# A change to a kernel

A Trainium2 kernel in raw Bass. Each change is traced through the code before it is run; then its result is given, and at the end why.

## The inputs

The reference program's inputs, by name, type and shape:

~~~text
x: float32 [4, 512, 256]
ctx_1024: float32 [4, 512, 256]
L0_ffn_rms_w: float32 [256]
L0_ffn_gate_w: float32 [8, 256]
L0_ffn_W1: float32 [8, 256, 1024]
L0_ffn_b1: float32 [8, 1024]
L0_ffn_W2: float32 [8, 1024, 256]
L0_ffn_b2: float32 [8, 256]
L1_xattn_Wq: float32 [256, 256]
L1_xattn_bq: float32 [256]
L1_xattn_Wk: float32 [256, 256]
L1_xattn_bk: float32 [256]
L1_xattn_Wv: float32 [256, 256]
L1_xattn_bv: float32 [256]
L1_xattn_Wo: float32 [256, 256]
L1_xattn_bo: float32 [256]
L1_ffn_gate_w: float32 [256, 8]
L1_ffn_w1: float32 [8, 256, 1024]
L1_ffn_w2: float32 [8, 1024, 256]
~~~

## The kernel

This version passes the check below. Parts that the changes do not touch are left out, as marked.

~~~python
from contextlib import ExitStack
import concourse.bass as bass
from concourse import mybir
ALU = mybir.AluOpType
ACT = mybir.ActivationFunctionType
AX = mybir.AxisListType
F32 = mybir.dt.float32
F32R = mybir.dt.float32r
BF16 = mybir.dt.bfloat16
I32 = mybir.dt.int32
U32 = mybir.dt.uint32
P = 128
B, T, D = 4, 512, 256
H, HD = 16, 16
E, F = 8, 1024
NT = B * T // P
TB = T // P
DC = D // P
FC = F // P
HG = 4
NG = H // HG
SLOTS = B * NG
STEPS = SLOTS * TB
VW = 32
PAIR = 2
HALF_P = P // 2
QK_ROWS = 3 * HD
BIAS_ROWS = 4
MAX_ROWS = 2 * PAIR
AHEAD = 8
SEL_TILES = B * T // P + E - 1
# ... lines 32 to 38 left out
        self.eng, self.sem, self.n = eng, sem, 0
# ... lines 40 to 55 left out
    for _ in range(3):
# ... lines 57 to 59 left out
class Memory:
# ... lines 61 to 67 stand in the diff
        for n in range(n_pieces.get(job[0], 1)):
            pieces.setdefault((t, pos), []).append((job, n))
            if n + 1 < n_pieces.get(job[0], 1):
                t, pos = (t, 1) if pos == 0 else (t + 1, 0)
        ended.setdefault((t, pos), []).append(job)
    for s in range(SLOTS):
        put(("m", s), 4 * s - 4)
    if layer == 0:
        first = [("q", 0), ("q", 1)]
        q_at = {i: (-6, -4)[i % 2] if i < 4 else 16 * (i // 2) - (26, 22)[i % 2] for i in range(2, 2 * B)}
# ... lines 78 to 91 stand in the diff
        for b in range(B):
# ... lines 93 to 99 left out
    steps = range(-AHEAD, STEPS + 12)
    index = {}
    for job in first + [job for t in steps for pos in range(2) for job, n in pieces.get((t, pos), []) if n == 0]:
        index[job] = len(index)
# ... lines 104 to 109 left out
        for half in range(2):
# ... lines 111 to 115 left out
def attention(nc, m, layer, dram):
    first, pieces, ended, steps, index, q_at = attention_schedule(layer)
# ... lines 118 to 120 left out
    M_ROWS = QK_ROWS + n_bias
    S_ROWS = M_ROWS + MAX_ROWS
    NV = 2 if layer == 0 else B
    with ExitStack() as ctx:
        def sb(name, shape, dt):
            return ctx.enter_context(nc.sbuf_tensor(f"a{layer}_{name}", shape, dt))
        def sem(name):
            return m.ctx.enter_context(nc.semaphore(f"a{layer}_{name}"))
        ka = sb("ka", [P, 2, NG, PAIR, T], F32R)
# ... lines 130 to 138 stand in the diff
        neg_max = sb("neg_max", [P, 2, TB, 2, 2, PAIR], F32R)
# ... lines 140 to 145 left out
        rstd = sb("rstd", [P, NT], F32)
# ... lines 147 to 152 stand in the diff
            sin_t = sb("sin_t", [P, T], F32)
            turn_a = sb("turn_a", [P, 2, DC, 2 * P], F32)
# ... lines 155 to 177 stand in the diff
        xn_ready = sem("xn_ready")
        misc_full = sem("misc_full")
        misc_free = sem("misc_free")
# ... lines 181 to 186 left out
        v_ready = sem("v_ready")
        pv_done = sem("pv_done")
# ... lines 189 to 191 left out
        pool_chain = sem("pool_chain")
# ... lines 193 to 200 stand in the diff
        channels = "(c p) t -> p c t"
# ... lines 202 to 207 stand in the diff
        def store_keys(eng, b):
            for r, part in enumerate((0, 0, 1)):
                eng.dma_start(k_scr[b, r].rearrange(channels, p=P), kst[:, part].bitcast(F32)).then_inc(k_stored if b else k_first, 16)
# ... lines 211 to 219 left out
        def split_keys(eng, chain, b):
            keys_free(eng, b)
            chain.link(eng.tensor_copy(kst[:, 0], kf[:]))
            eng.tensor_tensor(kst[:, 1], kf[:], kst[:, 0].bitcast(F32), ALU.subtract).then_inc(k_ready, 1)
        def rotated_keys(eng, chain, b):
            eng.wait_ge(ctx_in[b % 2], 16 * n_ctx * (b // 2 + 1))
            if b:
                eng.wait_ge(k_ready, b)
            eng.tensor_tensor(kf[:], ctx_t[:, b % 2], cos_t[:].unsqueeze(1).to_broadcast([P, DC, T]), ALU.mult)
            eng.tensor_tensor(kf2[:, 0], ctx_t[:, b % 2, 1], sin_t[:], ALU.mult)
            chain.link(eng.tensor_tensor(kf2[:, 1], ctx_t[:, b % 2, 0], sin_t[:], ALU.mult))
            eng.tensor_tensor(kf[:, 0], kf[:, 0], kf2[:, 0], ALU.subtract)
            chain.link(eng.tensor_tensor(kf[:, 1], kf[:, 1], kf2[:, 1], ALU.add))
            split_keys(eng, chain, b)
        def split_queries(eng, chain, i):
# ... lines 235 to 249 left out
            eng.tensor_tensor(qst[:, j, 1], q, qst[:, j, 0].bitcast(F32), ALU.subtract).then_inc(q_ready, 1)
        with nc.Block() as block:
# ... lines 252 to 288 stand in the diff
                    if b >= 2:
                        sp.wait_ge(st_full, 8 * (s - 2 * NG + 1))
                    for par in range(2):
                        rows = slice(par * HALF_P + M_ROWS, par * HALF_P + S_ROWS)
                        sp.dma_start(qa[rows, b % 2, g].bitcast(F32),
                                     max_t[MAX_ROWS * par:MAX_ROWS * (par + 1), s % 2].bitcast(F32).unsqueeze(1).to_broadcast([MAX_ROWS, PAIR, T])).then_inc(max_in[s % 2], 16)
                if layer == 0:
# ... lines 296 to 298 left out
                    sp.dma_start(cos_t[:], dram["cos_t"]).then_inc(consts_in, 16)
                    sp.dma_start(sin_t[:], dram["sin_t"]).then_inc(consts_in, 16)
                    sp.dma_start(ctx_v[:, 0], dram["ctx"][0].rearrange("p (j d) -> p j d", j=TB)).then_inc(ctx_in[0], 16)
                    for b in range(1, B):
                        load_x(b)
# ... lines 304 to 329 stand in the diff
                        for part in range(2):
# ... lines 331 to 336 left out
            def _(pool):
# ... lines 338 to 352 left out
                def queries(i):
                    split_queries(pool, chain, i)
                    if i >= 2:
# ... lines 356 to 394 stand in the diff
                            if t == max(16 * b - 33, -AHEAD):
# ... lines 396 to 398 left out
                    for pos in range(2):
# ... lines 400 to 409 stand in the diff
                                pool.wait_ge(misc_free, index[job] + 1)
                                xs = x[:, TB * b:TB * (b + 1), g * HG * HD:(g + 1) * HG * HD]
                                pool.tensor_tensor(xs, xs, att[:, s % 2], ALU.add).then_inc(att_added, 1)
                    if layer == 1:
# ... lines 414 to 419 stand in the diff
            def _(pe):
                def job_m(job, n):
# ... lines 422 to 427 left out
                def job_o(job, n):
                    s = job[1]
                    pe.wait_ge(out_copied, s + 1)
                    for qt in range(TB):
                        ins = pe.transpose(misc[:, qt * P:(qt + 1) * P], out_sb[:, s % 2, qt * P:(qt + 1) * P], m.ident[:])
# ... lines 433 to 461 stand in the diff
                    for qt in range(TB):
                        ins = pe.transpose(misc[:, qt * P:(qt + 1) * P], att[:, qt, c * P:(c + 1) * P], m.ident[:])
                    return ins
                def job_a(job, jj):
                    _, b, half = job
                    qt = 2 * half + jj
                    pe.wait_ge(misc_free, index["at", b, 1] + 1)
# ... lines 469 to 479 stand in the diff
                        ins.then_inc(misc_full, 1)
                def take_unit(kind, n):
                    at = place[kind, n]
# ... lines 483 to 486 left out
                def maxima_scores(n):
# ... lines 488 to 490 left out
                    p, qt = w // TB, w % TB
# ... lines 492 to 498 stand in the diff
                        ins = pe.matmul(to[:, par], qa[rows, b % 2, g, p, qt * P:(qt + 1) * P], ka[rows, b % 2, g, p], start=True, stop=True)
# ... lines 500 to 513 left out
                def weigh(t, half):
# ... lines 515 to 518 left out
                    cols = slice(half * T // 2, (half + 1) * T // 2)
# ... lines 520 to 526 stand in the diff
                                pe.wait_ge(out_copied, s)
# ... lines 528 to 530 left out
                    if half == 1:
# ... lines 532 to 541 stand in the diff
                        scores(2 * t + half)
# ... lines 543 to 547 left out
            def _(act):
                def act_job(job):
                    if job[0] in ("o", "a"):
                        return
                    act.wait_ge(misc_full, index[job] + 1)
                    if job[0] == "m":
                        s = job[1]
                        if s >= 2:
# ... lines 556 to 588 stand in the diff
                        k = 2 * i + j
                        to, of = xn[:, i % 2, j], x[:, k]
                        if layer == 0:
# ... lines 592 to 605 stand in the diff
                            normed(i)
# ... lines 607 to 622 left out
            def _(dve):
                chain = Counter(dve, dve_chain)
                def added(b):
                    dve.wait_ge(x_in[b], 16)
                    y = probs[:].rearrange("p a h t -> p (a h t)")
                    for i in range(TB * b, TB * (b + 1)):
                        ins = dve.scalar_tensor_tensor(x[:, i], y[:, D * i:D * (i + 1)], m.score[:, i:i + 1], x[:, i], ALU.mult, ALU.add)
                    chain.link(ins)
                def tile_stats(b0, b1):
                    tiles = range(TB * b0, TB * b1)
                    cols = slice(TB * b0, TB * b1)
                    for i in tiles:
                        if layer == 0:
                            dve.wait_ge(x_in[i // TB], 16)
                        ins = dve.bn_stats(stats[:, i], x[:, i])
                    chain.link(ins)
                    for i in tiles:
                        ins = dve.bn_aggr(mv[:, i], stats[:, i])
                    chain.link(ins)
                    rsqrt(dve, chain, rstd[:, cols], mv[:, cols, 1], [z[:, cols] for z in tmp], 1.0, LN_EPS)
                    dve.scalar_tensor_tensor(neg_mean[:, cols], mv[:, cols, 0], -1.0, rstd[:, cols], ALU.mult, ALU.mult).then_inc(stats_done, 1)
# ... lines 644 to 683 left out
                if layer == 0:
                    dve.wait_ge(consts_in, 16 * n_const)
# ... lines 686 to 700 stand in the diff
        def sem(name):
            return m.ctx.enter_context(nc.semaphore(f"e0_{name}"))
        x = m.x
        xn = sb("xn", [P, NT, D], F32)
        xnt = sb("xnt", [P, 4, DC, 2, P], F32)
# ... lines 706 to 709 left out
        steps = sb("steps", [P, NT], F32)
        before = sb("before", [P, E, E], F32)
# ... lines 712 to 744 left out
        high = sb("high", [P, SEL_TILES], F32)
# ... lines 746 to 750 left out
        xs = sb("xs", [P, 2, D], F32)
# ... lines 752 to 757 stand in the diff
        xl_ready = sem("xl_ready")
        xt_full = sem("xt_full")
        xt_copied = sem("xt_copied")
# ... lines 761 to 777 left out
# ... lines 778 to 783 stand in the diff
        with nc.Block() as block:
            @block.sync
            def _(sp):
                for dst, src in consts:
                    sp.dma_start(dst[:], dram[src]).then_inc(consts_in, 16)
# ... lines 789 to 794 stand in the diff
# ... lines 795 to 799 left out
# ... lines 800 to 805 stand in the diff
            def _(pool):
# ... lines 807 to 816 left out
                for n in range(n_tiles):
                    gather(n + 2)
                    pool.wait_ge(y_copied, n + 1)
# ... lines 820 to 830 stand in the diff
# ... lines 831 to 841 left out
            def _(pe):
# ... lines 843 to 849 stand in the diff
                        if r >= 4:
                            pe.wait_ge(xt_copied, r - 3)
# ... lines 852 to 859 left out
                    pe.wait_ge(xt_copied, r - 1)
                    for j in range(2):
                        i = 2 * (r - 2) + j
# ... lines 863 to 870 stand in the diff
                              onehot_b[:, i:i + 1].to_broadcast([P, NT - 1 - i, E]), start=(i == 0), stop=False, skip_group_check=True)
                pe.matmul(m.ps_misc[:, 0:NT * E], upper_b[:], flat, start=False, stop=True, skip_group_check=True)
# ... lines 873 to 879 stand in the diff
                ins.then_inc(table_full, 1)
                def turn(k):
# ... lines 882 to 888 stand in the diff
                def turn_of_loop(it, ks=range(2)):
                    for k in ks:
# ... lines 891 to 906 left out
                        for fc in range(FC):
                            if fc % 4 == 0:
                                pe.wait_ge(hid_ready, 8 * n + 4 + fc)
                            ins = pe.matmul(m.ps_max[:, k, 0:D], hid[:, k, fc], wts[:, k, w1_cols + fc * D:w1_cols + (fc + 1) * D], start=(fc == 0), stop=(fc == FC - 1))
# ... lines 911 to 916 stand in the diff
# ... lines 917 to 997 left out
def moe_top_k(nc, m, dram):
    with ExitStack() as ctx:
        def sb(name, shape, dt):
            return ctx.enter_context(nc.sbuf_tensor(f"e1_{name}", shape, dt))
        def sem(name):
            return m.ctx.enter_context(nc.semaphore(f"e1_{name}"))
# ... lines 1004 to 1009 left out
        xn = sb("xn", [P, NT, D], F32)
        xnt = sb("xnt", [P, 4, 2, DC, P], F32)
# ... lines 1012 to 1023 left out
        rows = sb("rows", [PICKS, 2, T // 2], F32)
# ... lines 1025 to 1028 left out
        first = sb("first", [P, NE], F32)
# ... lines 1030 to 1040 left out
        consts_in = sem("consts_in")
# ... lines 1042 to 1046 left out
        xt_copied = sem("xt_copied")
# ... lines 1048 to 1077 left out
        with nc.Block() as block:
# ... lines 1079 to 1162 left out
                def keep_awake(n):
                    for _ in range(n):
                        pe.matmul(m.ps_st[:, 3, 0:P], m.ident[:], m.ident[:], start=True, stop=True)
# ... lines 1166 to 1235 left out
            def _(dve):
# ... lines 1237 to 1312 left out
                for b in range(B):
# ... lines 1314 to 1317 left out
                    dve.tensor_tensor(x[:, TB * b:TB * (b + 1)], x[:, TB * b:TB * (b + 1)], half_b[:, b % 2], ALU.add).then_inc(out_ready, 1)
# ... lines 1319 to 1324 stand in the diff
    m.ps_ring = ctx.enter_context(nc.psum_tensor("ps_ring", [P, 6, 512], F32))
    m.ps_max = m.ps_ring[:, 0:2]
    m.ps_st = m.ps_ring[:, 2:6]
    m.ps_out = ctx.enter_context(nc.psum_tensor("ps_out", [P, 512], F32))
    m.ps_misc = ctx.enter_context(nc.psum_tensor("ps_misc", [P, 512], F32))
    m.ident_in = ctx.enter_context(nc.semaphore("ident_in"))
    for name, shape in (("q_scr", (B, 3, D, T)), ("k_scr", (B, 3, D, T)),
                        ("ys", (B * T + SEL_TILES * P, D)), ("xl", (B * T, D)), ("acc", (B * T, D))):
        dram[name] = nc.dram_tensor(f"scratch_{name}", shape, F32).ap()
# ... lines 1334 to 1337 left out
        _, stages = setup(nc, ctx, dram)
# ... lines 1339 to 1351 left out
    bias = (scaled[:, None] * np.arange(T, dtype=f)[None]).reshape(NG, PAIR, 2, T).transpose(2, 0, 1, 3).astype(f)
# ... lines 1353 to 1374 left out
def laid_out(np, i):
    chunks = lambda w: np.ascontiguousarray(w.reshape(DC, P, -1).transpose(1, 0, 2))
    ctx = np.asarray(i["ctx_1024"])
    turned = np.arange(D).reshape(H // 2, 2, HD).transpose(2, 1, 0).reshape(D)
    ctx_t = ctx.transpose(0, 2, 1)[:, turned].reshape(B, DC, P, T).transpose(0, 2, 1, 3).reshape(B, P, DC * T)
    tiled = lambda a: np.ascontiguousarray(a.reshape(B, TB, P, D).transpose(0, 2, 1, 3).reshape(B, P, TB * D))
    rep = lambda v: np.ascontiguousarray(np.broadcast_to(v, (P, v.shape[-1])))
# ... lines 1382 to 1387 left out
    return {
# ... lines 1389 to 1392 left out
# ... lines 1393 to 1399 stand in the diff
def kernel(**inputs):
# ... lines 1401 to 1405 left out
    arrays, dram = {}, {}
    for name, a in {**laid_out(np, inputs), **shape_constants(np)}.items():
        arrays[f"in_{name}"] = a
        dram[name] = nc.dram_tensor(f"in_{name}", a.shape, _mybir.dt.from_np(a.dtype), kind="ExternalInput").ap()
    dram["out"] = nc.dram_tensor("out_x", (B, T, D), F32, kind="ExternalOutput").ap()
    program(nc, dram)
    return run(nc, [arrays], core_ids=[0]).results[0]["out_x"]
~~~

## The check

Each version is built for the chip and then run in the instruction-level simulator with its race detector on. The run must end, and the outputs must be finite and agree with the reference within bounds. A version can fail by a data race, a semaphore race, a deadlock, NaN or inf, wrong values, a read of memory that it has not written, or a refusal by the build. The simulator fills memory that was never written with NaN and refuses most reads of bytes that still belong to an earlier tile.

## Change 1, to the kernel above

~~~diff
--- before.py
+++ after.py
@@ -61,7 +61,7 @@
     pass
 def attention_schedule(layer):
     pieces, ended = {}, {}
-    n_pieces = {"k": 2, "v": 2, "a": 2}
+    n_pieces = {"a": 2}
     if layer == 1:
         n_pieces["q"] = 2
     def put(job, t, pos=1):
@@ -78,14 +78,11 @@
         for i, t in q_at.items():
             put(("q", i), t)
     else:
-        first = [("k", 0, 0), ("k", 0, 1), ("v", 0, 0), ("v", 0, 1), ("k", 1, 0), ("k", 1, 1)]
-        first += [("qt", 0), ("qt", 1), ("q", 0), ("q", 1), ("v", 1, 0), ("v", 1, 1), ("k", 2, 0), ("k", 2, 1)]
+        first = [("qt", 0), ("qt", 1), ("q", 0), ("q", 1)]
         q_at = {i: (-7, -5)[i % 2] if i < 4 else 16 * (i // 2) - (30, 26)[i % 2] for i in range(2, 2 * B)}
         for i, t in q_at.items():
             put(("qt", i), t)
             put(("q", i), t + 1, 0)
-        for n, job in enumerate((("v", 2, 0), ("v", 2, 1), ("k", 3, 0), ("k", 3, 1), ("v", 3, 0), ("v", 3, 1))):
-            put(job, (-2, 1, 5, 9, 10, 13)[n], 0)
     for s in range(SLOTS):
         put(("o", s), 4 * s + 7)
     if layer == 1:
@@ -130,9 +127,6 @@
         qa = sb("qa", [P, 2, NG, PAIR, T], F32R)
         probs = sb("probs", [P, 3, HG, T], F32)
         vaug = sb("vaug", [P, NV, TB, H, VW], F32)
-        ctx_t = sb("ctx_t", [P, 2, DC, T], F32)
-        kf = sb("kf", [P, DC, T], F32)
-        kst = sb("kst", [P, 2, DC, T], F32R)
         qx = sb("qx", [P, 2, DC, 2 * P], F32)
         qst = sb("qst", [P, 2, 2, DC, 2 * P], F32R)
         xn = sb("xn", [P, 2, 2, D], F32)
@@ -147,6 +141,9 @@
         neg_mean = sb("neg_mean", [P, NT], F32)
         tmp = [sb(f"tmp{i}", [P, NT], F32) for i in range(2)]
         if layer == 0:
+            ctx_t = sb("ctx_t", [P, 2, DC, T], F32)
+            kf = sb("kf", [P, DC, T], F32)
+            kst = sb("kst", [P, 2, DC, T], F32R)
             ctx_v = sb("ctx_v", [P, 2, TB, D], F32)
             kf2 = sb("kf2", [P, DC, T], F32)
             cos_t = sb("cos_t", [P, T], F32)
@@ -155,23 +152,28 @@
             turn_b = sb("turn_b", [P, 2, DC, 2 * P], F32)
             att = sb("att", [P, 2, TB, HG * HD], F32)
         else:
-            wq, wk, wv, wo = (sb(f"w{c}", [P, DC, D], F32) for c in "qkvo")
-            bqk = sb("bqk", [P, 2, DC], F32)
-            bv = sb("bv", [P, D], F32)
-            bo = sb("bo", [P, D], F32)
+            wq, wv, wo, bqk, ctx_t = m.wq, m.wv, m.wo, m.bqk, m.ctx_t
+            bo = sb("bo_all", [P, D], F32)
+            exp_first = sb("exp_first", [P, 1], F32)
             xnt = sb("xnt", [P, 2, DC, 2 * P], F32)
             att = sb("att", [P, TB, D], F32)
             att_t = sb("att_t", [P, DC, T], F32)
         x_in = [sem(f"x_in{b}") for b in range(B)]
-        consts_in = sem("consts_in")
+        if layer == 0:
+            consts_in = sem("consts_in")
+            ctx_in = [sem(f"ctx_in{i}") for i in range(2)]
+            k_ready = sem("k_ready")
+            k_first = sem("k_first")
+            k_stored = sem("k_stored")
+        else:
+            k_loaded = [[sem(f"k_loaded{i}{part}") for part in range(2)] for i in range(2)]
+            v_full = sem("v_full")
+            bo_full = sem("bo_full")
+            bo_ready = sem("bo_ready")
         rows_in = sem("rows_in")
-        ctx_in = [sem(f"ctx_in{i}") for i in range(2)]
         vaug_set = sem("vaug_set")
-        k_ready = sem("k_ready")
         q_ready = sem("q_ready")
-        k_first = sem("k_first")
         q_first = sem("q_first")
-        k_stored = sem("k_stored")
         q_stored = [sem(f"q_stored{i}") for i in range(2)]
         loaded = [sem(f"loaded{i}") for i in range(2)]
         stats_done = sem("stats_done")
@@ -193,8 +195,8 @@
         x = m.x
         misc = m.ps_misc
         ring = m.ps_ring
-        n_const = 2 if layer == 0 else 7
-        n_ctx = 2 if layer == 0 else 1
+        n_const = 2
+        n_ctx = 2
         n_rows = 6 if layer == 0 else 2
         k_scr = dram["k_scr"]
         q_scr = dram["q_scr"]
@@ -202,6 +204,8 @@
         def unit(kind, n):
             r = 2 * (place[kind, n] % 3)
             return ring[:, r:r + 2]
+        def bank(job):
+            return ring[:, index[job]] if layer == 1 and job in first else misc
         def groups(b, part):
             cut = 1 if b == 0 else 2
             return (0, cut) if part == 0 else (cut, NG)
@@ -252,37 +256,44 @@
             @block.sync
             def _(sp):
                 def load_ctx(b):
-                    if layer == 0 and b >= 2:
+                    if b >= 2:
                         sp.wait_ge(k_ready, b - 1)
                         sp.wait_ge(v_ready, b - 1)
-                    if layer == 1 and b >= 2:
-                        sp.wait_ge(misc_free, index["v", b - 2, 1] + 1)
                     sp.dma_start(ctx_t[:, b % 2], dram["ctx_t"][b].rearrange("p (c t) -> p c t", c=DC)).then_inc(ctx_in[b % 2], 16)
-                    if layer == 0:
-                        sp.dma_start(ctx_v[:, b % 2], dram["ctx"][b].rearrange("p (j d) -> p j d", j=TB)).then_inc(ctx_in[b % 2], 16)
+                    sp.dma_start(ctx_v[:, b % 2], dram["ctx"][b].rearrange("p (j d) -> p j d", j=TB)).then_inc(ctx_in[b % 2], 16)
                 def load_x(b):
                     sp.dma_start(x[:, TB * b:TB * (b + 1)], dram["x"][b].rearrange("p (j d) -> p j d", j=TB)).then_inc(x_in[b], 16)
                 def load_y(b):
                     y = probs[:].rearrange("p a h t -> p (a h t)")[:, TB * D * b:TB * D * (b + 1)].rearrange("p (j d) -> p j d", j=TB)
                     sp.dma_start(y, dram["ys"][T * b:T * (b + 1)].rearrange("(j p) d -> p j d", p=P)).then_inc(x_in[b], 16)
+                def rows_in_place(dst, scr, b, part, par):
+                    g0, g1 = groups(b, part)
+                    rows = slice(par * HALF_P, par * HALF_P + QK_ROWS)
+                    cols = slice((par * HG * PAIR + PAIR * g0) * T, (par * HG * PAIR + PAIR * g1) * T)
+                    return sp.dma_start(dst[rows, b % 2, g0:g1].rearrange("r g p t -> r (g p t)").bitcast(F32),
+                                        scr[b].rearrange("r (d h) t -> (r d) (h t)", d=HD)[:, cols])
+                def load_keys(b, part):
+                    for par in range(2):
+                        rows_in_place(ka, k_scr, b, part, par).then_inc(k_loaded[b % 2][part], 16)
                 def load(b, part):
                     if part == 0:
                         if b == 0:
-                            sp.wait_ge(k_first, 48)
+                            if layer == 0:
+                                sp.wait_ge(k_first, 48)
                             sp.wait_ge(q_first, 96)
                         else:
-                            sp.wait_ge(k_stored, 48 * b)
+                            if layer == 0:
+                                sp.wait_ge(k_stored, 48 * b)
                             for j in range(2):
                                 sp.wait_ge(q_stored[j], 48 * b)
                         if b >= 2:
                             sp.wait_ge(st_full, 8 * NG * (b - 1))
-                    g0, g1 = groups(b, part)
+                    if layer == 1 and b >= 2:
+                        load_keys(b, part)
                     for par in range(2):
-                        rows = slice(par * HALF_P, par * HALF_P + QK_ROWS)
-                        cols = slice((par * HG * PAIR + PAIR * g0) * T, (par * HG * PAIR + PAIR * g1) * T)
-                        for dst, scr in ((qa, q_scr), (ka, k_scr)):
-                            sp.dma_start(dst[rows, b % 2, g0:g1].rearrange("r g p t -> r (g p t)").bitcast(F32),
-                                         scr[b].rearrange("r (d h) t -> (r d) (h t)", d=HD)[:, cols]).then_inc(loaded[part], 16)
+                        rows_in_place(qa, q_scr, b, part, par).then_inc(loaded[part], 16)
+                        if layer == 0:
+                            rows_in_place(ka, k_scr, b, part, par).then_inc(loaded[part], 16)
                 def load_max(s):
                     b, g = s // NG, s % NG
                     sp.wait_ge(misc_free, index["m", s] + 1)
@@ -304,26 +315,23 @@
                     load_ctx(1)
                 else:
                     load_y(0)
-                    load_ctx(0)
-                    for dst, src in ((wk, "wk"), (bqk, "bqk"), (wv, "wv"), (bv, "bv"), (wq, "wq")):
-                        sp.dma_start(dst[:], dram[src]).then_inc(consts_in, 16)
-                    load_ctx(1)
-                    for b in range(1, B):
-                        load_y(b)
-                    for dst, src in ((wo, "wo"), (bo, "bo")):
-                        sp.dma_start(dst[:], dram[src]).then_inc(consts_in, 16)
-                sp.wait_ge(k_ready, 1)
-                store_keys(sp, 0)
+                    load_y(1)
+                    load_keys(0, 0)
+                    load_y(2)
+                    load_y(3)
+                    load_keys(0, 1)
+                if layer == 0:
+                    sp.wait_ge(k_ready, 1)
+                    store_keys(sp, 0)
                 sp.wait_ge(q_ready, 2)
                 for i in range(2):
                     store_queries(sp, i)
-                if layer == 1:
-                    load_ctx(2)
                 for part in range(2):
                     load(0, part)
+                if layer == 1:
+                    for part in range(2):
+                        load_keys(1, part)
                 for t in steps:
-                    if layer == 1 and t == steps[0]:
-                        load_ctx(3)
                     for b in range(1, B):
                         if layer == 0 and b >= 2 and t == 16 * b - 38:
                             load_ctx(b)
@@ -356,39 +364,20 @@
                         pool.wait_ge(q_ready, i + 1)
                         store_queries(pool, i)
                 def keys(b):
-                    if layer == 0:
-                        rotated_keys(pool, chain, b)
-                    else:
-                        pool.wait_ge(misc_free, index["k", b, 1] + 1)
-                        split_keys(pool, chain, b)
+                    rotated_keys(pool, chain, b)
                     if b:
                         pool.wait_ge(k_ready, b + 1)
                         store_keys(pool, b)
                 def values(b):
-                    if layer == 0:
-                        if b >= 2:
-                            pool.wait_ge(pv_done, 16 * (b - 1))
-                        pool.wait_ge(vaug_set, 1)
-                        pool.wait_ge(ctx_in[b % 2], 16 * n_ctx * (b // 2 + 1))
-                        pool.tensor_copy(vaug[:, b % 2, :, :, 0:HD], ctx_v[:, b % 2].rearrange("p j (h d) -> p j h d", d=HD)).then_inc(v_ready, 1)
-                        return
-                    pool.wait_ge(misc_free, index["v", b, 1] + 1)
-                    for j in range(TB):
-                        v = vaug[:, b, j, :, 0:HD]
-                        ins = pool.tensor_tensor(v, v, bv[:].rearrange("p (h d) -> p h d", d=HD), ALU.add)
-                    ins.then_inc(v_ready, 1)
-                pool.wait_ge(consts_in, 16 * n_const)
+                    if b >= 2:
+                        pool.wait_ge(pv_done, 16 * (b - 1))
+                    pool.wait_ge(vaug_set, 1)
+                    pool.wait_ge(ctx_in[b % 2], 16 * n_ctx * (b // 2 + 1))
+                    pool.tensor_copy(vaug[:, b % 2, :, :, 0:HD], ctx_v[:, b % 2].rearrange("p j (h d) -> p j h d", d=HD)).then_inc(v_ready, 1)
                 if layer == 0:
+                    pool.wait_ge(consts_in, 16 * n_const)
                     queries(0)
                     values(0)
-                else:
-                    keys(0)
-                    values(0)
-                    keys(1)
-                    queries(0)
-                    queries(1)
-                    values(1)
-                    keys(2)
                 for t in steps:
                     if layer == 0:
                         for b in range(1, B):
@@ -400,10 +389,6 @@
                         for job in ended.get((t, pos), []):
                             if job[0] == "q":
                                 queries(job[1])
-                            if job[0] == "k" and job[2] == 1:
-                                keys(job[1])
-                            if job[0] == "v" and job[2] == 1:
-                                values(job[1])
                             if job[0] == "o" and layer == 0:
                                 s = job[1]
                                 b, g = s // NG, s % NG
@@ -414,6 +399,7 @@
                         for b in range(B):
                             if t == max(16 * b - 12, -2):
                                 pool.wait_ge(xn_ready, 4 * (b + 1))
+                                pool.wait_ge(bo_ready, 1)
                                 xs = x[:, TB * b:TB * (b + 1)]
                                 pool.tensor_tensor(xs, xs, bo[:].unsqueeze(1).to_broadcast([P, TB, D]), ALU.add).then_inc(att_added, 1)
             @block.tensor
@@ -433,29 +419,35 @@
                     return ins
                 def job_xt(job, n):
                     i = job[1]
+                    to = bank(job)
                     pe.wait_ge(xn_ready, 2 * (i + 1))
                     for c in range(DC):
                         for j in range(2):
-                            ins = pe.transpose(misc[:, (2 * c + j) * P:(2 * c + j + 1) * P], xn[:, i % 2, j, c * P:(c + 1) * P], m.ident[:])
+                            ins = pe.transpose(to[:, (2 * c + j) * P:(2 * c + j + 1) * P], xn[:, i % 2, j, c * P:(c + 1) * P], m.ident[:])
                     return ins
                 def job_q1(job, o):
                     i = job[1]
                     if o == 0:
                         pe.wait_ge(misc_free, index["qt", i] + 1)
                     for c in range(DC):
-                        ins = pe.matmul(misc[:, 2 * o * P:2 * (o + 1) * P], wq[:, c, o * P:(o + 1) * P], xnt[:, i % 2, c], start=(c == 0), stop=(c == DC - 1))
+                        ins = pe.matmul(bank(job)[:, 2 * o * P:2 * (o + 1) * P], wq[:, c, o * P:(o + 1) * P], xnt[:, i % 2, c], start=(c == 0), stop=(c == DC - 1))
                     return ins
-                def job_k(job, c):
-                    _, b, o = job
-                    pe.wait_ge(ctx_in[b % 2], 16 * (b // 2 + 1))
-                    return pe.matmul(misc[:], wk[:, c, o * P:(o + 1) * P], ctx_t[:, b % 2, c], start=(c == 0), stop=(c == DC - 1))
-                def job_v(job, jj):
-                    _, b, half = job
-                    pe.wait_ge(ctx_in[b % 2], 16 * (b // 2 + 1))
-                    j = 2 * half + jj
+                def values(n):
+                    b, half = n // 2, n % 2
+                    if n >= 2:
+                        pe.wait_ge(v_ready, n - 1)
+                    for jj in range(2):
+                        j = 2 * half + jj
+                        for c in range(DC):
+                            ins = pe.matmul(ring[:, 4 + n % 2, jj * D:(jj + 1) * D], ctx_t[:, b, c, j * P:(j + 1) * P], wv[:, c], start=(c == 0), stop=(c == DC - 1))
+                    ins.then_inc(v_full, 1)
+                def bias_out():
                     for c in range(DC):
-                        ins = pe.matmul(misc[:, jj * D:(jj + 1) * D], ctx_t[:, b % 2, c, j * P:(j + 1) * P], wv[:, c], start=(c == 0), stop=(c == DC - 1))
-                    return ins
+                        ins = pe.matmul(m.ps_out[:, 0:D], m.bv_t[:, c:c + 1].to_broadcast([P, P]), wo[:, c], start=(c == 0), stop=(c == DC - 1))
+                    ins.then_inc(bo_full, 1)
+                def keep_awake(n):
+                    for _ in range(n):
+                        pe.matmul(misc[:, 0:P], m.ident[:], m.ident[:], start=True, stop=True)
                 def job_at(job, n):
                     _, b, c = job
                     pe.wait_ge(misc_free, index["o", NG * b + NG - 1] + 1)
@@ -469,11 +461,11 @@
                     for c in range(DC):
                         ins = pe.matmul(misc[:, jj * D:(jj + 1) * D], att_t[:, c, qt * P:(qt + 1) * P], wo[:, c], start=(c == 0), stop=(c == DC - 1))
                     return ins
-                run = {"m": job_m, "o": job_o, "k": job_k, "v": job_v, "at": job_at, "a": job_a,
+                run = {"m": job_m, "o": job_o, "at": job_at, "a": job_a,
                        "q": job_xt if layer == 0 else job_q1, "qt": job_xt}
-                last_piece = {"k": 1, "v": 1, "a": 1, "q": layer}
+                last_piece = {"a": 1, "q": layer}
                 def piece(job, n):
-                    if n == 0 and index[job]:
+                    if n == 0 and index[job] and not (layer == 1 and job in first):
                         pe.wait_ge(misc_free, index[job])
                     ins = run[job[0]](job, n)
                     if n == last_piece.get(job[0], 0):
@@ -492,7 +484,11 @@
                     b, g = s // NG, s % NG
                     for part in range(2):
                         if w == 0 and g == groups(b, part)[0]:
-                            pe.wait_ge(loaded[part], 64 * (b + 1))
+                            if layer == 0:
+                                pe.wait_ge(loaded[part], 64 * (b + 1))
+                            else:
+                                pe.wait_ge(loaded[part], 32 * (b + 1))
+                                pe.wait_ge(k_loaded[b % 2][part], 32 * (b // 2 + 1))
                     to = take_unit("m", n)
                     for par in range(2):
                         rows = slice(par * HALF_P, par * HALF_P + M_ROWS)
@@ -520,7 +516,7 @@
                     if half == 0:
                         pe.wait_ge(exp_done, 2 * t + 2)
                         if kc == 0:
-                            pe.wait_ge(v_ready, b + 1)
+                            pe.wait_ge(v_ready, b + 1 if layer == 0 else 2 * (b + 1))
                             if layer == 1:
                                 pe.wait_ge(vaug_set, 1)
                             if s:
@@ -532,10 +528,20 @@
                         ins.then_inc(pv_done, 1)
                 pe.wait_ge(m.ident_in, 16)
                 if layer == 1:
-                    pe.wait_ge(consts_in, 16 * n_const)
+                    pe.wait_ge(m.a1_consts_in, 80)
+                    for n in range(4):
+                        values(n)
                 for job in first:
                     for n in range(last_piece.get(job[0], 0) + 1):
                         piece(job, n)
+                if layer == 1:
+                    for n in range(4, 2 * B):
+                        values(n)
+                    bias_out()
+                    keep_awake(24)
+                    pe.wait_ge(misc_free, len(first))
+                    pe.wait_ge(v_ready, 2 * B)
+                    pe.wait_ge(bo_ready, 1)
                 pe.wait_ge(rows_in, 16 * n_rows)
                 for t in steps:
                     for half in range(2):
@@ -556,33 +562,26 @@
                             act.wait_ge(max_in[s % 2], 32 * (s // 2))
                         nc.scalar.copy(max_t[:, s % 2], misc[0:2 * MAX_ROWS]).then_inc(misc_free, 1)
                     elif job[0] == "qt":
-                        nc.scalar.copy(xnt[:, job[1] % 2], misc[:].rearrange("p (c t) -> p c t", c=DC)).then_inc(misc_free, 1)
+                        nc.scalar.copy(xnt[:, job[1] % 2], bank(job)[:].rearrange("p (c t) -> p c t", c=DC)).then_inc(misc_free, 1)
                     elif job[0] == "q":
                         i = job[1]
                         if i >= 2:
                             act.wait_ge(q_ready, max(i - 1, 2))
-                        src = misc[:].rearrange("p (c t) -> p c t", c=DC)
+                        src = bank(job)[:].rearrange("p (c t) -> p c t", c=DC)
                         if layer == 0:
                             nc.scalar.copy(qx[:, i % 2], src).then_inc(misc_free, 1)
                         else:
+                            to = qst[:, i, 0] if i < 2 else qx[:, i % 2]
                             for o in range(DC):
-                                ins = nc.scalar.activation(qx[:, i % 2, o], src[:, o], ACT.Identity, bias=bqk[:, 0, o:o + 1])
+                                ins = nc.scalar.activation(to[:, o], src[:, o], ACT.Identity, bias=bqk[:, 0, o:o + 1])
                             ins.then_inc(misc_free, 1)
-                    elif job[0] == "k":
-                        _, b, o = job
-                        if b:
-                            act.wait_ge(k_ready, b)
-                        nc.scalar.activation(kf[:, o], misc[:], ACT.Identity, bias=bqk[:, 1, o:o + 1]).then_inc(misc_free, 1)
-                    elif job[0] == "v":
-                        _, b, half = job
-                        nc.scalar.copy(vaug[:, b, 2 * half:2 * half + 2, :, 0:HD], misc[:].rearrange("p (j h d) -> p j h d", j=2, d=HD)).then_inc(misc_free, 1)
                     elif job[0] == "at":
                         _, b, c = job
                         if b:
                             act.wait_ge(misc_full, index["a", b - 1, 1] + 1)
                         nc.scalar.copy(att_t[:, c], misc[:]).then_inc(misc_free, 1)
                 def normed(i):
-                    act.wait_ge(stats_done, 1 if i < 2 else 2)
+                    act.wait_ge(stats_done, (1 if i < 2 else 2) if layer == 0 else min(i // 2 + 1, 3))
                     if i >= 2:
                         act.wait_ge(misc_full, index[norm_kind, i - 2] + 1)
                     for j in range(2):
@@ -592,14 +591,24 @@
                             to = to.rearrange("p (d e h) -> p h e d", e=2, d=HD)
                             of = of.rearrange("p (h e d) -> p h e d", e=2, d=HD)
                         nc.scalar.activation(to, of, ACT.Identity, bias=neg_mean[:, k:k + 1], scale=rstd[:, k:k + 1]).then_inc(xn_ready, 1)
+                def values(n):
+                    b, half = n // 2, n % 2
+                    act.wait_ge(v_full, n + 1)
+                    nc.scalar.copy(vaug[:, b, 2 * half:2 * half + 2, :, 0:HD], ring[:, 4 + n % 2].rearrange("p (j h d) -> p j h d", j=2, d=HD)).then_inc(v_ready, 1)
                 if layer == 1:
-                    act.wait_ge(consts_in, 16 * n_const)
+                    nc.scalar.activation(exp_first[:], m.ident[:, 0:1], ACT.Exp)
+                    act.wait_ge(m.a1_consts_in, 80)
                     act.wait_ge(vaug_set, 1)
+                    for n in range(4):
+                        values(n)
                 for job in first:
                     if job == (norm_kind, 0):
                         normed(0)
                         normed(1)
                     act_job(job)
+                if layer == 1:
+                    for n in range(4, 2 * B):
+                        values(n)
                 for t in steps:
                     for i in range(2, 2 * B):
                         if t == max(q_at[i] - 3, steps[0]):
@@ -686,15 +695,33 @@
                     rotated_keys(dve, chain, 0)
                     split_queries(dve, chain, 1)
                 else:
-                    for b in range(1, B):
+                    added(1)
+                    tile_stats(1, 2)
+                    for i in range(2):
+                        dve.wait_ge(misc_free, index["q", i] + 1)
+                        for o in range(DC):
+                            ins = dve.scalar_tensor_tensor(qst[:, i, 1, o], bank(("q", i))[:, 2 * o * P:2 * (o + 1) * P], bqk[:, 0, o:o + 1], qst[:, i, 0, o].bitcast(F32), ALU.add, ALU.subtract)
+                        ins.then_inc(q_ready, 1)
+                    for b in range(2, B):
                         added(b)
-                tile_stats(1, B)
+                    dve.wait_ge(bo_full, 1)
+                    dve.tensor_tensor(bo[:], m.ps_out[:, 0:D], m.bo[:], ALU.add).then_inc(bo_ready, 1)
+                tile_stats(1 if layer == 0 else 2, B)
                 for t in steps:
                     for half in range(2):
                         maxima(2 * (t + AHEAD) + half)
                         for job in ended.get((t, half), []):
                             dve_job(job)
+    if layer == 1:
+        m.between.close()
 def moe_top1(nc, m, dram):
+    def kept(name, shape, dt):
+        return m.between.enter_context(nc.sbuf_tensor(f"a1_{name}", shape, dt))
+    m.ctx_t = kept("ctx_t", [P, B, DC, T], F32)
+    m.wq, m.wv, m.wo = (kept(f"w{c}", [P, DC, D], F32) for c in "qvo")
+    m.bqk = kept("bqk", [P, 2, DC], F32)
+    m.bv_t = kept("bv_t", [P, DC], F32)
+    m.bo = kept("bo", [P, D], F32)
     with ExitStack() as ctx:
         def sb(name, shape, dt):
             return ctx.enter_context(nc.sbuf_tensor(f"e0_{name}", shape, dt))
@@ -752,6 +779,10 @@
         xst = sb("xst", [P, 2, DC, P], F32)
         hid = sb("hid", [P, 2, FC, P], F32)
         ys = sb("ys", [P, 2, D], F32)
+        wk = sb("wk", [P, DC, D], F32)
+        minus = sb("minus", [P, P], F32R)
+        kst = sb("kst", [P, B, 2, DC, T], F32R)
+        silu_first = sb("silu_first", [P, 1], F32)
         consts_in = sem("consts_in")
         xl_stored = sem("xl_stored")
         stats_done = sem("stats_done")
@@ -778,6 +809,21 @@
         y_copied = sem("y_copied")
         y_stored = [sem(f"y_stored{i}") for i in range(2)]
         dve_chain = sem("dve_chain")
+        wk_in = sem("wk_in")
+        ctx_in = [sem(f"ctx_in{b}") for b in range(B)]
+        m.a1_consts_in = sem("a1_consts_in")
+        m.k_stored = sem("k_stored")
+        k_full = sem("k_full")
+        k_high = sem("k_high")
+        k_rest = sem("k_rest")
+        k_low = sem("k_low")
+        N_KEYS = B * DC
+        def key_bank(u):
+            return m.ps_max[:, u] if u < 2 else m.ps_st[:, (u - 2) % 3]
+        def store_keys(eng, b):
+            eng.wait_ge(k_low, DC * (b + 1))
+            for r, part in enumerate((0, 0, 1)):
+                eng.dma_start(dram["k_scr"][b, r].rearrange("(c p) t -> p c t", p=P), kst[:, b, part].bitcast(F32)).then_inc(m.k_stored, 16)
         consts = ((rms_t, "rms_t"), (gate, "gate0"), (upper, "upper"), (tie, "tie"), (steps, "steps"), (before, "before"), (tile_no, "tile_no"), (lane_no, "lane_no"), (place, "place"))
         w1_cols = DC * F
         n_tiles = SEL_TILES
@@ -789,6 +835,8 @@
                 for b in range(B):
                     sp.wait_ge(xl_ready, TB * (b + 1))
                     sp.dma_start(dram["xl"][T * b:T * (b + 1)].rearrange("(j p) d -> p j d", p=P), xn[:, TB * b:TB * (b + 1)]).then_inc(xl_stored, 16)
+                for b in range(2):
+                    store_keys(sp, b)
                 sp.wait_ge(routed, 1)
                 def turn_of_loop(i, ks=range(2)):
                     for k in ks:
@@ -800,6 +848,7 @@
                         sp.dma_start(wts[:, k, w1_cols:], dram["w0"][bass.ds(e, 1), :, w1_cols:].rearrange("a p f -> (a p) f")).then_inc(w2_in[k], 16)
                 turns(sp, n_tiles // 2, turn_of_loop)
                 turn_of_loop(n_tiles // 2, range(1))
+                sp.wait_ge(m.k_stored, 48 * B)
                 for k in range(2):
                     sp.wait_ge(y_stored[k], 16 * ((n_tiles + 1 - k) // 2))
             @block.gpsimd
@@ -820,11 +869,47 @@
                     pool.indirect_dma_start(dram["ys"], bass.IndirectOffsetOnAxis(to_row[:, n:n + 1], 0), ys[:, n % 2], None).then_inc(y_stored[n % 2], 16)
             @block.scalar
             def _(act):
+                def load_ctx(b):
+                    act.dma_start(m.ctx_t[:, b], dram["ctx_t"][b].rearrange("p (c t) -> p c t", c=DC)).then_inc(ctx_in[b], 16)
+                def high(u):
+                    act.wait_ge(k_full, u + 1)
+                    nc.scalar.activation(kst[:, u // DC, 0, u % DC], key_bank(u), ACT.Identity, bias=m.bqk[:, 1, u % DC:u % DC + 1]).then_inc(k_high, 1)
+                def low(u):
+                    act.wait_ge(k_rest, u + 1)
+                    nc.scalar.activation(kst[:, u // DC, 1, u % DC], key_bank(u), ACT.Identity, bias=m.bqk[:, 1, u % DC:u % DC + 1]).then_inc(k_low, 1)
+                load_ctx(0)
+                act.dma_start(wk[:], dram["wk"]).then_inc(wk_in, 16)
+                act.dma_start(m.bqk[:], dram["bqk"]).then_inc(wk_in, 16)
+                nc.scalar.activation(minus[:], m.ident[:], ACT.Identity, scale=-1.0)
+                for b in range(1, B):
+                    load_ctx(b)
+                for dst, src in ((m.wv, "wv"), (m.wq, "wq"), (m.bv_t, "bv_t"), (m.wo, "wo"), (m.bo, "bo")):
+                    act.dma_start(dst[:], dram[src]).then_inc(m.a1_consts_in, 16)
                 for i in range(NT):
-                    act.wait_ge(stats_done, 1)
+                    if i == 0:
+                        act.wait_ge(stats_done, 1)
                     nc.scalar.activation(xn[:, i], x[:, i], ACT.Identity, bias=neg_mean[:, i:i + 1], scale=rstd[:, i:i + 1]).then_inc(xl_ready, 1)
+                    if i == 3:
+                        act.wait_ge(wk_in, 32)
+                        high(0)
+                    if i == 5:
+                        high(1)
+                low(0)
+                low(1)
+                high(2)
                 act.wait_ge(max_off, 1)
                 nc.scalar.activation(prob[:], work[:], ACT.Exp).then_inc(exp_done, 1)
+                high(3)
+                low(2)
+                low(3)
+                high(4)
+                for u in range(5, N_KEYS):
+                    high(u)
+                    low(u - 1)
+                low(N_KEYS - 1)
+                for b in range(2, B):
+                    store_keys(act, b)
+                nc.scalar.activation(silu_first[:], m.ident[:, 0:1], ACT.Silu)
                 def turn_of_loop(it, ks=range(2)):
                     for k in ks:
                         n = it * 2 + k
@@ -843,7 +928,22 @@
                 def keep_awake(n):
                     for _ in range(n):
                         pe.matmul(m.ps_st[:, 3, 0:P], m.ident[:], m.ident[:], start=True, stop=True)
-                keep_awake(48)
+                def keys(u):
+                    b, o = u // DC, u % DC
+                    if o == 0:
+                        pe.wait_ge(ctx_in[b], 16)
+                    if u >= 5:
+                        pe.wait_ge(k_low, u - 2)
+                    for c in range(DC):
+                        ins = pe.matmul(key_bank(u), wk[:, c, o * P:(o + 1) * P], m.ctx_t[:, b, c], start=(c == 0), stop=False, skip_group_check=True)
+                    ins.then_inc(k_full, 1)
+                def keys_rest(u):
+                    pe.wait_ge(k_high, u + 1)
+                    pe.matmul(key_bank(u), minus[:], kst[:, u // DC, 0, u % DC], start=False, stop=True, skip_group_check=True).then_inc(k_rest, 1)
+                keep_awake(20)
+                pe.wait_ge(wk_in, 32)
+                keys(0)
+                keys(1)
                 for r in range(NT // 2 + 2):
                     if r < NT // 2:
                         pe.wait_ge(xl_ready, 2 * r + 2)
@@ -863,8 +963,14 @@
                         for c in range(DC):
                             ins = pe.matmul(m.ps_out[:, i * E:(i + 1) * E], xnt[:, (r - 2) % 4, c, j], gate[:, c], start=(c == 0), stop=(c == DC - 1))
                     ins.then_inc(logits_full, 1)
-                keep_awake(20)
+                keys_rest(0)
+                keys_rest(1)
+                pe.wait_ge(xt_copied, NT // 2)
+                keys(2)
+                keys(3)
+                keys_rest(2)
                 pe.wait_ge(onehot_ready, 1)
+                pe.wait_ge(k_low, 2)
                 flat = onehot_b[:].rearrange("p n e -> p (n e)")
                 for i in range(NT - 1):
                     pe.matmul(m.ps_misc[:, (i + 1) * E:NT * E].rearrange("p (n e) -> p n e", e=E), ones_b[:],
@@ -873,7 +979,11 @@
                 for i in range(NT):
                     ins = pe.matmul(m.ps_max[:, 0, 0:E], ones_b[:], onehot_b[:, i], start=(i == 0), stop=(i == NT - 1))
                 ins.then_inc(ranks_full, 1)
-                keep_awake(30)
+                keys_rest(3)
+                keys(4)
+                for u in range(5, N_KEYS):
+                    keys(u)
+                    keys_rest(u - 1)
                 pe.wait_ge(places_ready, 1)
                 for i in range(NT):
                     ins = pe.matmul(m.ps_max[:, 1, 0:2 * SEL_TILES], in_lane[:, i], numbers_b[:, i].rearrange("p a n -> p (a n)"), start=(i == 0), stop=(i == NT - 1))
@@ -882,7 +992,9 @@
                     for c in range(DC):
                         ins = pe.transpose(m.ps_misc[:, c * P:(c + 1) * P], xs[:, k, c * P:(c + 1) * P], m.ident[:])
                     return ins
+                keys_rest(N_KEYS - 1)
                 keep_awake(28)
+                pe.wait_ge(k_low, N_KEYS)
                 pe.wait_ge(xs_in[0], 16)
                 ins = turn(0)
                 ins.then_inc(xst_full, 1)
@@ -911,6 +1023,7 @@
                         ins.then_inc(y_full, 1)
                 turns(pe, n_tiles // 2, turn_of_loop)
                 turn_of_loop(n_tiles // 2, range(1))
+                keep_awake(16)
             @block.vector
             def _(dve):
                 chain = Counter(dve, dve_chain)
@@ -1319,6 +1432,7 @@
 def setup(nc, ctx, dram):
     m = Memory()
     m.ctx = ctx
+    m.between = ctx.enter_context(ExitStack())
     m.x = ctx.enter_context(nc.sbuf_tensor("x_res", [P, NT, D], F32))
     m.ident = ctx.enter_context(nc.sbuf_tensor("ident", [P, P], F32))
     m.score = ctx.enter_context(nc.sbuf_tensor("score", [P, NT], F32))
@@ -1393,7 +1507,7 @@
         "wq": chunks(np.asarray(i["L1_xattn_Wq"]).T[:, turned]), "wk": chunks(np.asarray(i["L1_xattn_Wk"]).T[turned][:, turned]),
         "wv": chunks(np.asarray(i["L1_xattn_Wv"]).T[turned]), "wo": chunks(np.asarray(i["L1_xattn_Wo"]).T),
         "bqk": np.ascontiguousarray(np.stack([np.asarray(i["L1_xattn_bq"])[turned].reshape(DC, P).T, np.asarray(i["L1_xattn_bk"])[turned].reshape(DC, P).T], axis=1)),
-        "bv": rep(np.asarray(i["L1_xattn_bv"])), "bo": rep(np.asarray(i["L1_xattn_bo"])),
+        "bv_t": np.ascontiguousarray(np.asarray(i["L1_xattn_bv"]).reshape(DC, P).T), "bo": rep(np.asarray(i["L1_xattn_bo"])),
         "gate1": chunks(np.asarray(i["L1_ffn_gate_w"])),
         "w1": np.ascontiguousarray(np.concatenate(experts(np.asarray(i["L1_ffn_w1"]), np.asarray(i["L1_ffn_w2"])), axis=2)),
     }
~~~

### Trace

1. The diff in order.
- The schedule drops the k and v jobs. Layer 1 `first` becomes qt0, qt1, q0, q1.
- In attention, ctx_t, kf and kst become layer 0 only. Layer 1 takes wq, wv, wo, bqk and ctx_t from `m`, adds `bo_all` and `exp_first`, and gains `k_loaded`, `v_full`, `bo_full` and `bo_ready`. `bank(job)` sends the first jobs to ring banks 0-3.
- SP: `rows_in_place` and `load_keys`; key loads are split from query loads.
- Pool: key and value work goes from layer 1; x += bo waits `bo_ready`.
- PE: `values` in ring 4/5, `bias_out` in ps_out, `keep_awake` in misc.
- ACT: values, q0/q1 straight into qst, new `stats_done` counts. DVE: low halves of q0/q1, and the bias sum.
- moe_top1: kept tensors, layer 1 keys made in ps_max and ps_st, stored to k_scr, new loads on the ACT queue.
- Setup: `m.between`. Host: `bv` becomes `bv_t`.

2. Does the lifetime of the kept tensors hold? They are entered before e0's stack. e0 closes, then a1 opens and closes, and `m.between.close()` follows after a1's `with`. That is last in, first out. The name `a1_bo` does not clash, since the new tensor is `bo_all`.

3. Space. Layer 1 loses ctx_t 8192, kf 4096, kst 8192, four weights 8192 and bv/bo 2048 bytes. It gains ctx_t 16384, three weights 6144 and two bo 2048, so it shrinks. moe_top1 gains 23576 kept + 2048 + 512 + 32768, about 59 KB. Its large tensors (x 16384, xn 16384, xnt 8192, hid 8192, two weight slots of 17440) leave wide room below 208 KiB.

4. moe keys, first trips. PE waits `wk_in` 32 and `ctx_in[0]` 16, and keys(0), keys(1) fill ps_max 0 and 1 with `stop=False`. Could another start clear their bits before `keys_rest`? The logits go to ps_out. The transpose bank is in left-out lines, but their guard `xt_copied, r - 3` has period four, as ps_st has. `first_mm` acts on its own bank, as the Trainium skill's PSUM page states. No other printed start falls in ps_max in between.

5. `keys_rest(u)` waits `k_high, u + 1`. ACT wrote `minus` before high(0), so that wait covers both operands. The bank then holds K - hi, where hi = round(K + b); `low` adds b and gives K + b - hi. `minus` and kst are both F32R, written by ACT. The algebra is right.

6. Bank reuse: keys(2), (3), (4) use ps_st 0, 1, 2, after `xt_copied, NT // 2` = 8. keys(5) returns to ps_st 0 and waits k_low 3, which is low(2). keys(7) takes ps_st 2 and waits k_low 5, low(4). The count matrix in ps_max 0 and the table in ps_max 1 come after `k_low, 2`. The expert loop comes after `k_low, N_KEYS` = 8.

7. Do PE and ACT lock?
- ACT: high0, high1, low0, low1, high2, exp, high3, low2, low3, high4, then high(u), low(u-1), and low7.
- PE: keys0, keys1, transposes, rest0, rest1, keys2, keys3, rest2, one-hot work, rest3, keys4, keys5, rest4, keys6, rest5, keys7, rest6, places, rest7.
- rest2 needs k_high 3, which ACT reaches after low1. rest3 needs high3, after exp. keys5 needs low2, which needs rest2. high5 needs keys5, which is before rest4; low4 follows it. keys7 needs low4.
- high(1) stands after i=5, and keys(1) precedes the transposes, so no ring closes. Printed ACT work that DVE needs (exp) stands before high3. low7 needs rest7, after places. No printed key wait sits on DVE.

8. Stores. SP waits k_low 2 and 4 for batches 0 and 1, ACT waits 6 and 8 for batches 2 and 3. Twelve DMAs give 192, and `wait_ge(m.k_stored, 48 * B)` asks for 192, the full count. Thus intermediate counts from two queues do not matter. The DMA page requires the complete increment before dependent reads, and SP holds it before layer 1's load_keys.

9. The function `high` shadows the tensor `high`. It is local to the scalar body, whose shown instructions do not read the tensor.

10. Layer 1 values. PE waits `a1_consts_in` 80, five DMAs. values(2) waits v_ready 1 and values(3) waits 2, met by ACT's values(0), (1). values(4) waits 3, which frees bank 4. ctx_t was complete through `ctx_in` in moe. Two groups share a bank, but jj=0 is finished before jj=1 starts, so cleared bits cost nothing. The last v_ready is 8, and weigh asks `2 * (b + 1)`, 8 at b=3.

11. First jobs: qt0 to ring 0 after xn_ready 2, qt1 to ring 1 after 4, q0 to ring 2 after misc_free 1, q1 to ring 3 after 2. ACT frees them 1..4. DVE waits misc_free 3 and 4 before reading banks 2 and 3, so ACT's read of that bank has ended and its next read is elsewhere. DVE computes (src + b) - hi with one PSUM tensor input, which is legal.

12. Could maxima scores overwrite ring 2/3 while DVE reads? PE waits `bo_ready`, incremented by a later DVE instruction, and the DVE queue is strict FIFO. Rings 4/5 are closed by `v_ready, 2 * B`, rings 0/1 by `misc_free, len(first)` = 4. The same `bo_ready` follows all `added(b)`, so y in probs is consumed before scores can lead to an exp.

13. q_ready: DVE gives 1 and 2. ACT's q2 waits 2 before qx is used, so Pool's third increment is ordered behind them. q4 waits 3. SP's wait is 2.

14. stats_done: tile_stats(0,1) is taken as unchanged in left-out lines; then (1,2) gives 2 and (2,B) gives 3. `min(i // 2 + 1, 3)` yields 1, 1, 2, 2, 3, 3, 3, 3. Tiles 4-7 belong to i=2,3, covered by 2.

15. Bias folding. Softmax rows sum to one, so bv adds bv·Wo. `bv_t[p, c]` is bv[cP+p], matching wo's chunk c; only ctx rows are turned, not V columns. The broadcast stationary operand gives the same row on every partition. ps_out is read by DVE before `bo_ready` lets weigh write it. m.bo is covered through PE's 80 and `bo_full`.

16. Key loads: each (b, part) adds 32. b=0, 1 wait 32 and b=2, 3 wait 64 on their own parity. For b=2, load_keys stands behind st_full 32, when batch 0's scores are done. `loaded[part]` now gets 32 per batch, matching `32 * (b + 1)`.

17. Removed waits: layer 1 Pool no longer waits consts_in, and its bo read has `bo_ready`. keep_awake(16) at the moe's end writes ps_st 3 after hid_ready 8n+8 of the last tile, so ACT's reads have ended. The semaphore total rises by 12 and cannot be formed from printed lines.

18. Weighing: no printed line leads to a failure. The riskiest new access is the reuse of ring 2/3 after DVE's direct PSUM read, closed by `pe.wait_ge(bo_ready, 1)`; next are the key banks, closed by `pe.wait_ge(k_low, u - 2)`. Remaining risk is in left-out lines and the semaphore count. The forecast is a pass.

Verdict before the run: it passes the check (chance of passing: 82 in 100).

### Result

The version passed the check. It also gave the right result on a Trainium2 chip.

## Why change 1 passed

A near version failed with a data race:

~~~text
RaceCondition: Single-core race (core 0)
WRITE(a1_vaug) without proper synchronization with prior op READ(e0_kst) that updates e0_k_stored to 128, but this WRITE only waited on e0_k_stored >= 96. The prior op is SDMA packets on HWDGE queue of Activation (qActDynamicHW) engines 0,1,2,3,4,5,6,7,8,9,10,11,12,13,14,15 (#12 on engine 0).
Prior Instruction I-3532 : ACT DMACopy out=[dt.float32@scratch_k_scr_set+917504:[[512, 128], [65536, 2], [1, 512]]] in=[dt.float32@e0_kst_set+4096:[[8192, 128], [512, 2], [1, 512]]] queue=qActDynamicHW mode=Copy oob_is_err=True cce_op=AluOpType.bypass single_packet=False ant_dge_precooked=True  update:S[e0_k_stored]+=16
[cut]
~~~

From that version to this one:

~~~diff
--- before.py
+++ after.py
@@ -315,5 +315,4 @@
                     load_ctx(1)
                 else:
-                    sp.wait_ge(m.k_stored, 48 * B)
                     load_y(0)
                     load_y(1)
@@ -449,5 +448,5 @@
                 def keep_awake(n):
                     for _ in range(n):
-                        pe.matmul(m.ps_out[:, D:D + P], m.ident[:], m.ident[:], start=True, stop=True)
+                        pe.matmul(misc[:, 0:P], m.ident[:], m.ident[:], start=True, stop=True)
                 def job_at(job, n):
                     _, b, c = job
@@ -850,4 +849,5 @@
                 turns(sp, n_tiles // 2, turn_of_loop)
                 turn_of_loop(n_tiles // 2, range(1))
+                sp.wait_ge(m.k_stored, 48 * B)
                 for k in range(2):
                     sp.wait_ge(y_stored[k], 16 * ((n_tiles + 1 - k) // 2))
~~~

The riskiest point is the reuse of `kst`'s SBUF bytes. `store_keys` reads `kst` by DMA, and `e0_kst` is freed when `moe_top1`'s stack closes, so attention's tensors can take its bytes. The passing version has SP run `sp.wait_ge(m.k_stored, 48 * B)` inside the moe block: twelve stores of 16, 192 in all. The next block's writers are therefore ordered after every store. That the end of the block carries SP's wait to the other engines follows from the clean run, not from a printed line.

In the near version the same wait was the first thing in SP's layer 1 load branch. It held back SP's loads, but not another engine's write into the reused bytes. The message shows this: `WRITE(a1_vaug)` had waited only for `e0_k_stored >= 96`, while the prior read brings it to 128. Offset 917504 is batch 2, r = 1, the eighth store, issued from ACT, and 8 x 16 = 128. The code does not show where 96 comes from, nor which instruction wrote.

The Trainium skill's DMA page gives the rule behind the wait: only the full completion increment shows that a DMA has finished; here that wait also has to reach the engines that reuse `kst`'s bytes before they write. The message supplies the overlap of the two tensors. The key arithmetic and the PSUM bank waits hold as printed.

The trace in hindsight. The forecast was right. Its reasons are incomplete at the real risk: step 8 counts the 192 correctly, but uses it only for the `k_scr` data ("before layer 1's load_keys"). It never asks who overwrites `kst` after `moe_top1` frees it. Of the tensors' lifetimes, step 2 checks only the order in which the stacks close, and step 18 names PSUM reuses as riskiest.

Recounted and correct: 23576 kept bytes, key banks and k_low values, v_ready 8, misc_free 4, 32 per key load, 12 more semaphores.

Steps 4, 14 and 17 lean on left-out lines: the transpose bank, the first `tile_stats`, and who reads ps_st 3. The pass settles those doubts for the simulator, and the semaphore total for the build.

To carry over. When DMAs read an SBUF tensor near the end of its scope, check that the full completion count is waited for before the point that orders every engine that may reuse the bytes; a wait on one queue in the next phase protects only that queue's later work and what waits on it.
